# The source of the tensor engine's warm-up operand and the semaphore that releases the warm-up matmuls

A Trainium2 kernel in raw Bass, reviewed for correctness before it was run.

## The reference

~~~python
import numpy as np
import jax
import jax.numpy as jnp
def _softmax(x, axis=-1):
    return jax.nn.softmax(x, axis=axis)
def _gelu(x):
    return jax.nn.gelu(x, approximate=True)
def _silu(x):
    return jax.nn.silu(x)
def _sigmoid(x):
    return jax.nn.sigmoid(x)
def _layernorm(x, axis=-1, eps=1e-05):
    m = jnp.mean(x, axis=axis, keepdims=True)
    v = jnp.var(x, axis=axis, keepdims=True)
    return (x - m) / jnp.sqrt(v + eps)
def _scatter_add(tgt, idx, src, axis=0):
    return tgt.at[idx].add(src)
def _segment_sum(src, seg, n):
    return jax.ops.segment_sum(src, seg, n)
kernel_name = 'mk_adj_resnorm_d2_adj_r2_2b12ed'
def setup_inputs(seed: int=0):
    np.random.seed(seed)
    _w = jnp.asarray
    def _rec_inputs():
        import jax
        import jax.numpy as jnp
        _gk = jax.random.key(seed)
        x = -0.000929 + 1 * jax.random.normal(jax.random.fold_in(_gk, 1), (2048, 128), jnp.float32)
        _w = (1.0 + jnp.arange(2048, dtype=jnp.float32)) ** (-0.5)
        _w = _w / _w.mean()
        _pij = jnp.clip(0.000976562 * _w[:, None] * _w[None, :], 0.0, 1.0)
        _a = jax.random.uniform(jax.random.fold_in(_gk, 2), (2048, 2048)) < _pij
        _a = jnp.logical_or(_a, jnp.eye(2048, dtype=bool))
        _af = _a.astype(jnp.float32)
        _af = _af * jax.random.uniform(jax.random.fold_in(_gk, 3), (2048, 2048), jnp.float32, 0.05, 1)
        adj = _af
        return (x, adj)
    x, adj = _rec_inputs()
    def _L0_gnn_setup():
        import jax, jax.numpy as jnp
        import numpy as np
        N = 4096
        D = 128
        key = jax.random.key(seed)
        kx, ka, kw1, kw2 = jax.random.split(key, 4)
        x = jax.random.normal(kx, (N, D), dtype=jnp.float32)
        A = jax.random.uniform(ka, (N, N), dtype=jnp.float32)
        s = 0.05
        W1 = jax.random.normal(kw1, (D, D), dtype=jnp.float32) * s
        b1 = jnp.zeros((D,), dtype=jnp.float32)
        W2 = jax.random.normal(kw2, (D, D), dtype=jnp.float32) * s
        b2 = jnp.zeros((D,), dtype=jnp.float32)
        return {'x': x, 'A': A, 'W1': W1, 'b1': b1, 'W2': W2, 'b2': b2}
    _L0_gnn_all = _L0_gnn_setup()
    _L0_gnn_in = {k: v for k, v in _L0_gnn_all.items() if k in ('W1', 'b1', 'W2', 'b2')}
    del _L0_gnn_all
    def _L1_gnn_setup():
        import jax, jax.numpy as jnp
        import numpy as np
        N = 4096
        F_IN = 128
        FILTERS = 128
        EDGE_PROB = 0.004
        key = jax.random.key(seed)
        k_x, k_a, k_w1, k_w2, k_w3 = jax.random.split(key, 5)
        x = jax.random.normal(k_x, (N, F_IN), dtype=jnp.float32)
        A = (jax.random.uniform(k_a, (N, N)) < EDGE_PROB).astype(jnp.float32)
        scale = 1.0 / np.sqrt(F_IN)
        W1 = jax.random.normal(k_w1, (F_IN, FILTERS), dtype=jnp.float32) * scale
        W2 = jax.random.normal(k_w2, (F_IN, FILTERS), dtype=jnp.float32) * scale
        W3 = jax.random.normal(k_w3, (F_IN, FILTERS), dtype=jnp.float32) * scale
        return {'x': x, 'A': A, 'W1': W1, 'W2': W2, 'W3': W3}
    _L1_gnn_all = _L1_gnn_setup()
    _L1_gnn_in = {k: v for k, v in _L1_gnn_all.items() if k in ('W1', 'W2', 'W3')}
    del _L1_gnn_all
    return {'x': x, 'adj': adj, 'L0_gnn_W1': _L0_gnn_in['W1'], 'L0_gnn_b1': _L0_gnn_in['b1'], 'L0_gnn_W2': _L0_gnn_in['W2'], 'L0_gnn_b2': _L0_gnn_in['b2'], 'L1_gnn_W1': _L1_gnn_in['W1'], 'L1_gnn_W2': _L1_gnn_in['W2'], 'L1_gnn_W3': _L1_gnn_in['W3']}
def reference(x, adj, L0_gnn_W1, L0_gnn_b1, L0_gnn_W2, L0_gnn_b2, L1_gnn_W1, L1_gnn_W2, L1_gnn_W3):
    import jax
    import jax.numpy as jnp
    def _L0_gnn_ref(x, A, W1, b1, W2, b2):
        import jax, jax.numpy as jnp
        import numpy as np
        N = 4096
        D = 128
        h = jax.nn.relu(jnp.matmul(A, jnp.matmul(x, W1)) + b1)
        h = jax.nn.relu(jnp.matmul(A, jnp.matmul(h, W2)) + b2)
        return h
    def _L1_gnn_ref(x, A, W1, W2, W3):
        import jax, jax.numpy as jnp
        import numpy as np
        N = 4096
        F_IN = 128
        FILTERS = 128
        EDGE_PROB = 0.004
        A2 = A @ A
        A3 = A2 @ A
        f1 = A @ x @ W1
        f2 = A2 @ x @ W2
        f3 = A3 @ x @ W3
        return (f1 + f2 + f3) / 3.0
    x = _layernorm(x + _L0_gnn_ref(x, adj, L0_gnn_W1, L0_gnn_b1, L0_gnn_W2, L0_gnn_b2), axis=-1)
    x = _layernorm(x + _L1_gnn_ref(x, adj, L1_gnn_W1, L1_gnn_W2, L1_gnn_W3), axis=-1)
    return x
_drawn_inputs = setup_inputs
def setup_inputs(seed=0):
    import zlib
    import numpy as np
    out = dict(_drawn_inputs(seed))
    spreads = {'L0_gnn_b1': (0.0, 0.1), 'L0_gnn_b2': (0.0, 0.1)}
    factors = {}
    for name, (base, spread) in spreads.items():
        noise = np.random.default_rng([zlib.crc32(name.encode()), seed]).standard_normal(out[name].shape)
        drawn = base * np.exp(spread * noise) if base else spread * noise
        out[name] = jnp.asarray(drawn.astype(out[name].dtype))
    for name, factor in factors.items():
        out[name] = (out[name] * factor).astype(out[name].dtype)
    return out
~~~

## The kernel before

This version failed with a data race:

~~~text
RaceCondition: Single-core race (core 0)
WRITE(ident_64) without proper synchronization with prior op READ(ident_64) which is PE instruction #9, but this WRITE is only synchronized with PE instructions through #0.
Prior Instruction I-254 :  PE Matmult out=[dt.float32@turned_set:[[512, 128], [1, 128]]] in=[dt.float32@ident_64_set:[[128, 128], [1, 128]], dt.float32@ident_64_set:[[128, 128], [1, 128]]] start_tensor_calc=True stop_tensor_calc=True tile_size=(128, 128) tile_position=(0, 0) 
Current Instruction I-199 :  PL TensorScalarAffineSelect out=[dt.float32@ident_64_set:[[128, 128], [1, 128]]] in=[R[Pool_val_1065353216_200], dt.float32@ident_64_set:[[128, 128], [1, 128]]] base=0 pattern=[[-1, 128]] channel_multiplier=1 compare_op=AluOpType.not_equal fill_value=nan  update:S[ident_ready]++1
~~~

~~~python
from contextlib import ExitStack
import concourse.bass as bass
from concourse import mybir
P = 128
N = 2048
D = 128
TILES = N // P
CHUNK = 512
CHUNKS = N // CHUNK
TPC = CHUNK // P
GROUPS = 4
STREAMED = TILES // GROUPS - 1
BLOCKS = GROUPS * STREAMED
RING = 4
HOPS = 5
NORMED = (1, 4)
HALVES = 2
EPS = 1e-5
WIDE = TILES
X_GROUPS = ((0, 1), (1, 4), (4, 8), (8, 12), (12, 16))
WARM = 9
F32 = mybir.dt.float32
F32R = mybir.dt.float32r
ALU = mybir.AluOpType
ACT = mybir.ActivationFunctionType
W2, B1, B2 = 0, D, D + 1
V3 = B2 + 1
PARAMS = V3 + D
def tile_order(hop):
    if hop != 2:
        return [(hop, c, k) for c in range(CHUNKS) for k in range(TILES)]
    early = TILES - TPC
    order = [(hop, c, k) for c in (0, 1) for k in range(early)]
    order += [(hop, c, k) for c in (0, 1) for k in range(early, TILES)]
    return order + [(hop, c, k) for c in (2, 3) for k in range(TILES)]
def wide_after(hop, c):
    return {(2, 0): 9, (2, 1): 11}.get((hop, c), 7)
def all_steps():
    order = [step for hop in range(HOPS) for step in tile_order(hop)]
    after = {order.index((hop, c, TILES - 1)) + wide_after(hop, c): (hop, c, WIDE)
             for hop in (2, 3) for c in range(CHUNKS)}
    steps = []
    for at, step in enumerate(order):
        steps.append(step)
        if at in after:
            steps.append(after[at])
    return steps
STEPS = all_steps()
def streamed(k):
    return k % (STREAMED + 1) != STREAMED
def end_of(hop, c):
    return STEPS.index((hop, c, TILES - 1)) + 1
def post_step(hop, c):
    return end_of(hop, c) + (8 if (hop, c) == (2, 1) else 4)
BEFORE = [0]
for _, _, _k in STEPS:
    BEFORE.append(BEFORE[-1] + streamed(_k))
ITEMS = BEFORE[-1]
OVERHANG = 8
def chunk_ends(n):
    return [(hop, c) for hop in range(HOPS) for c in range(CHUNKS)
            if (hop, c) != (HOPS - 1, CHUNKS - 1) and BEFORE[end_of(hop, c)] + RING == n]
def posts(n, later):
    return [(hop, c) for hop in range(HOPS) for c in range(CHUNKS)
            if (hop, c) != (HOPS - 1, CHUNKS - 1) and BEFORE[post_step(hop, c)] + RING + later == n]
def graph_layers(nc: bass.Bass, a_t, lead_in, x_rows, params, lifts, out_rows):
    with ExitStack() as ctx:
        place = [2048]
        def sb(name, shape, dt=F32):
            at = place[0]
            size = 4
            for n in shape[1:]:
                size *= n
            place[0] += (size + 31) // 32 * 32
            return nc.alloc_sbuf_tensor_at(name, shape, dt, offset=at)
        def psum(name, shape, dt=F32):
            return ctx.enter_context(nc.psum_tensor(name, shape, dt))
        def sem(name):
            return ctx.enter_context(nc.semaphore(name))
        adj = sb("adj", [P, CHUNKS, BLOCKS, CHUNK])
        lead_blocks = range(BLOCKS - 5, BLOCKS)
        lead = nc.alloc_sbuf_tensor_at("lead", [P, 1 + TILES, D], F32, offset=place[0] - 5 * CHUNK * 4)
        resident_high = sb("resident_high", [P, CHUNKS, GROUPS, CHUNK], F32R)
        resident_raw = nc.alloc_sbuf_tensor_at("resident_raw", [P, CHUNKS, GROUPS, CHUNK], F32, offset=place[0])
        resident_low = sb("resident_low", [P, CHUNKS, GROUPS, CHUNK], F32R)
        ring_high = sb("ring_high", [P, RING, CHUNK], F32R)
        ring_low = sb("ring_low", [P, RING, CHUNK], F32R)
        operand_high = sb("operand_high", [P, 2, TILES, D], F32R)
        operand_low = sb("operand_low", [P, 2, TILES, D], F32R)
        nodes = sb("nodes", [P, TILES, D])
        chunk_t = sb("chunk_t", [P, CHUNK])
        par = sb("par", [P, PARAMS])
        lift_high = sb("lift_high", [P, 2, D], F32R)
        lift_raw = nc.alloc_sbuf_tensor_at("lift_raw", [P, 2, D], F32, offset=place[0])
        lift_low = sb("lift_low", [P, 2, D], F32R)
        ident = sb("ident", [P, P])
        stats = sb("stats", [P, TPC, 6])
        moments = sb("moments", [P, TPC, 2])
        variance = sb("variance", [P, TPC])
        neg_mean = sb("neg_mean", [P, TPC])
        exponent = sb("exponent", [P, TPC])
        rstd = sb("rstd", [P, TPC])
        shift = sb("shift", [P, TPC])
        filters = psum("filters", [P, CHUNKS, CHUNK])
        pair = psum("pair", [P, 2, CHUNK])
        turned = psum("turned", [P, TPC, D])
        weighted = psum("weighted", [P, TPC, D])
        adj_in = [[sem(f"adj_in{c}_{n}") for n in range(BLOCKS)] for c in range(CHUNKS)]
        resident_in = [[sem(f"resident_in{c}_{j}") for j in range(GROUPS)] for c in range(CHUNKS)]
        lead_sems = [sem(f"lead_in{g}") for g in range(len(X_GROUPS))]
        layer_0_in = sem("layer_0_in")
        x_in = sem("x_in")
        lifts_in = sem("lifts_in")
        layer_1_in = sem("layer_1_in")
        ident_zero = sem("ident_zero")
        ident_ready = sem("ident_ready")
        first_multiplied = sem("first_multiplied")
        high_ready = sem("high_ready")
        low_ready = sem("low_ready")
        high_used = sem("high_used")
        low_used = sem("low_used")
        resident_high_ready = sem("resident_high_ready")
        resident_low_ready = sem("resident_low_ready")
        lift_high_ready = sem("lift_high_ready")
        lift_low_ready = sem("lift_low_ready")
        chunk_summed = sem("chunk_summed")
        chunk_evacuated = sem("chunk_evacuated")
        post_multiplied = sem("post_multiplied")
        operand_high_ready = sem("operand_high_ready")
        operand_low_ready = sem("operand_low_ready")
        residual_added = sem("residual_added")
        stats_ready = sem("stats_ready")
        moments_ready = sem("moments_ready")
        variance_ready = sem("variance_ready")
        exponent_ready = sem("exponent_ready")
        rstd_ready = sem("rstd_ready")
        shift_ready = sem("shift_ready")
        normalised = sem("normalised")
        out_stored = sem("out_stored")
        block = ctx.enter_context(nc.Block())
        half_tiles = TPC // HALVES
        last_hop_groups = [slice(c * TPC, (c + 1) * TPC) for c in range(CHUNKS - 1)]
        last_hop_groups += [slice(t, t + half_tiles) for t in range(TILES - TPC, TILES, half_tiles)]
        last_banks = [weighted, turned]
        whole_groups = len(NORMED) * CHUNKS - 1
        def sums_of(hop, c):
            if hop in (0, 1, 4):
                return filters[:, c, :]
            if hop == 2:
                return filters[:, 3, :] if c == 2 else pair[:, c % 3, :]
            return pair[:, (c + 1) % 2, :]
        def operands(hop, c):
            return len(X_GROUPS) + hop * CHUNKS + c + 1
        def residuals(hop, c):
            return NORMED.index(hop) * CHUNKS + c + 1
        def x_bank(g):
            return turned if g % 2 else weighted
        @block.sync
        def _(sp):
            def load(c, k):
                j, i = k // (STREAMED + 1), k % (STREAMED + 1)
                if i < STREAMED:
                    n = j * STREAMED + i
                    if c == CHUNKS - 1 and n == lead_blocks[0]:
                        sp.wait_ge(first_multiplied, len(X_GROUPS))
                    sp.dma_start(adj[:, c, n, :], a_t[c, :, k, :]).then_inc(adj_in[c][n], 16)
                else:
                    sp.dma_start(resident_raw[:, c, j, :], a_t[c, :, k, :]).then_inc(resident_in[c][j], 16)
            def lead_part(g):
                first, last = X_GROUPS[g]
                part = slice(first + (g > 0), last + 1)
                sp.dma_start(lead[:, part, :], lead_in[:, part, :]).then_inc(lead_sems[g], 16)
            lead_part(0)
            for k in range(1, TILES):
                if k == 1:
                    lead_part(1)
                elif k % TPC == 2 and k // TPC + 2 < len(X_GROUPS):
                    lead_part(k // TPC + 2)
                elif k == TILES - TPC:
                    sp.dma_start(par[:, W2:V3], params[:, W2:V3]).then_inc(layer_0_in, 16)
                load(0, k)
            for c in range(1, CHUNKS):
                for k in range(TILES):
                    if streamed(k):
                        sp.wait_ge(adj_in[c - 1][k // (STREAMED + 1) * STREAMED + k % (STREAMED + 1)], 16)
                    load(c, k)
            sp.dma_start(nodes[:], x_rows[:]).then_inc(x_in, 16)
            sp.dma_start(lift_raw[:], lifts[:]).then_inc(lifts_in, 16)
            sp.dma_start(par[:, V3:], params[:, V3:]).then_inc(layer_1_in, 16)
            for n, tiles in enumerate(last_hop_groups):
                sp.wait_ge(normalised, CHUNKS + n + 1)
                sp.dma_start(out_rows[:, tiles, :], nodes[:, tiles, :]).then_inc(out_stored, 16)
            sp.wait_ge(out_stored, 16 * len(last_hop_groups))
        @block.gpsimd
        def _(pool):
            nc.gpsimd.memset(ident[:], 0.0).then_inc(ident_zero, 1)
            pool.wait_ge(ident_zero, 1)
            nc.gpsimd.affine_select(out=ident[:], in_=ident[:], compare_op=ALU.not_equal, fill=1.0, base=0,
                                    pattern=[[-1, P]], channel_multiplier=1).then_inc(ident_ready, 1)
            nc.gpsimd.memset(exponent[:], -0.5).then_inc(exponent_ready, 1)
            pool.wait_ge(exponent_ready, 1)
            def root(n, part):
                pool.wait_ge(variance_ready, n + 1)
                nc.gpsimd.tensor_tensor(rstd[:, part], variance[:, part], exponent[:, part], ALU.pow
                                        ).then_inc(rstd_ready, 1)
            for n in range(whole_groups):
                if n:
                    pool.wait_ge(normalised, n)
                root(n, slice(0, TPC))
                pool.wait_ge(rstd_ready, n + 1)
                nc.gpsimd.tensor_tensor(shift[:], neg_mean[:], rstd[:], ALU.mult).then_inc(shift_ready, 1)
            pool.wait_ge(normalised, whole_groups)
            for half in range(HALVES):
                root(whole_groups + half, slice(half * half_tiles, (half + 1) * half_tiles))
        @block.tensor
        def _(pe):
            def first_products(g):
                pe.wait_ge(lead_sems[g], 16)
                if g >= 2:
                    pe.wait_ge(operand_low_ready, g - 1)
                first, last = X_GROUPS[g]
                for t in range(first, last):
                    done = nc.tensor.matmul(x_bank(g)[:, t - first, :], lead[:, 1 + t, :], lead[:, 0, :],
                                            start=True, stop=True)
                done.then_inc(first_multiplied, 1)
            def bank_free(hop, c):
                if hop == 0 and c == 0:
                    pe.wait_ge(operand_low_ready, len(X_GROUPS))
                elif hop in (0, 2, 3) and c > 0:
                    pe.wait_ge(operand_low_ready, operands(hop, c - 1))
                elif hop in NORMED and c > 0:
                    pe.wait_ge(residual_added, residuals(hop, c - 1))
                elif hop == 2:
                    pe.wait_ge(residual_added, CHUNKS)
            def post(hop, c):
                pe.wait_ge(chunk_evacuated, hop * CHUNKS + c + 1)
                if (hop, c) == (3, 0):
                    pe.wait_ge(layer_1_in, 16)
                bank_free(hop, c)
                for t in range(TPC):
                    tile = chunk_t[:, t * P:(t + 1) * P]
                    if hop in (0, 3):
                        w = V3 if hop else W2
                        last = nc.tensor.matmul(weighted[:, t, :], tile, par[:, w:w + D], start=True, stop=True)
                    else:
                        last = nc.tensor.transpose(turned[:, t, :], tile, ident[:])
                last.then_inc(post_multiplied, 1)
            def tile_products(hop, c, k, n):
                j, i = k // (STREAMED + 1), k % (STREAMED + 1)
                if k == WIDE:
                    bank = filters[:, c, :]
                    y_high, y_low = lift_high[:, hop - 2, :], lift_low[:, hop - 2, :]
                    first, last = hop == 2, False
                    if (hop, c) == (2, 0):
                        pe.wait_ge(lift_low_ready, 1)
                else:
                    bank = sums_of(hop, c)
                    y_high, y_low = operand_high[:, hop % 2, k, :], operand_low[:, hop % 2, k, :]
                    first, last = k == 0 and hop != 4, k == TILES - 1
                if i < STREAMED:
                    a_high, a_low = ring_high[:, n % RING, :], ring_low[:, n % RING, :]
                    pe.wait_ge(high_ready, n + 1)
                else:
                    a_high, a_low = resident_high[:, c, j, :], resident_low[:, c, j, :]
                    if hop == 0:
                        pe.wait_ge(resident_high_ready, c * GROUPS + j + 1)
                nc.tensor.matmul(bank, y_low, a_high, start=first, stop=False)
                used = nc.tensor.matmul(bank, y_high, a_high, start=False, stop=False)
                if i < STREAMED:
                    used.then_inc(high_used, 1)
                    pe.wait_ge(low_ready, n + 1)
                elif hop == 0:
                    pe.wait_ge(resident_low_ready, c * GROUPS + j + 1)
                used = nc.tensor.matmul(bank, y_high, a_low, start=False, stop=last)
                if i < STREAMED:
                    used.then_inc(low_used, 1)
                if k == TILES - 1:
                    used.then_inc(chunk_summed, 1)
            pe.wait_ge(ident_zero, 1)
            for _ in range(WARM):
                nc.tensor.matmul(turned[:, 0, :], ident[:], ident[:], start=True, stop=True)
            n = 0
            for at, (hop, c, k) in enumerate(STEPS):
                for h in range(HOPS):
                    for chunk in range(CHUNKS):
                        if (h, chunk) != (HOPS - 1, CHUNKS - 1) and post_step(h, chunk) == at:
                            post(h, chunk)
                if hop == 0 and c == 0:
                    for g, (first, _) in enumerate(X_GROUPS):
                        if max(first - 2, 0) == k or (first == 1 and k == 0):
                            first_products(g)
                    for g, (first, _) in enumerate(X_GROUPS):
                        if first == k:
                            pe.wait_ge(operand_low_ready, g + 1)
                elif c == 0 and k % TPC == 0 and k != WIDE:
                    pe.wait_ge(operand_low_ready, operands(hop - 1, k // TPC))
                tile_products(hop, c, k, n)
                n += streamed(k)
            pe.wait_ge(residual_added, residuals(HOPS - 1, CHUNKS - 2))
            for half in range(HALVES):
                pe.wait_ge(chunk_evacuated, HOPS * CHUNKS + half)
                for t in range(half_tiles):
                    k = half * half_tiles + t
                    last = nc.tensor.transpose(last_banks[half][:, t, :], chunk_t[:, k * P:(k + 1) * P], ident[:])
                last.then_inc(post_multiplied, 1)
        @block.scalar
        def _(act):
            def evacuate(hop, c):
                act.wait_ge(chunk_summed, hop * CHUNKS + c + 1)
                if hop or c:
                    act.wait_ge(post_multiplied, hop * CHUNKS + c)
                sums = sums_of(hop, c)
                if hop < 2:
                    if (hop, c) == (0, 0):
                        act.wait_ge(layer_0_in, 16)
                    b = B2 if hop else B1
                    nc.scalar.activation(chunk_t[:], sums, ACT.Relu, bias=par[:, b:b + 1]).then_inc(chunk_evacuated, 1)
                elif hop < 4:
                    nc.scalar.activation(chunk_t[:], sums, ACT.Copy).then_inc(chunk_evacuated, 1)
                else:
                    nc.scalar.activation(chunk_t[:], sums, ACT.Copy, scale=1.0 / 3.0).then_inc(chunk_evacuated, 1)
            def operand_tiles(hop, c):
                part = slice(c * TPC, (c + 1) * TPC)
                if hop == 1:
                    act.wait_ge(normalised, c + 1)
                    source = nodes[:, part, :]
                else:
                    act.wait_ge(post_multiplied, hop * CHUNKS + c + 1)
                    source = turned[:] if hop == 2 else weighted[:]
                nc.scalar.activation(operand_high[:, (hop + 1) % 2, part, :], source, ACT.Copy
                                     ).then_inc(operand_high_ready, 1)
            def x_tiles(g):
                first, last = X_GROUPS[g]
                act.wait_ge(first_multiplied, g + 1)
                nc.scalar.activation(operand_high[:, 0, first:last, :], x_bank(g)[:, 0:last - first, :], ACT.Copy
                                     ).then_inc(operand_high_ready, 1)
            def norm_apply(hop, c):
                act.wait_ge(shift_ready, residuals(hop, c))
                for t in range(TPC):
                    tile = nodes[:, c * TPC + t, :]
                    last = nc.scalar.activation(tile, tile, ACT.Identity, bias=shift[:, t:t + 1],
                                                scale=rstd[:, t:t + 1])
                last.then_inc(normalised, 1)
            def visits(n):
                for hop, c in chunk_ends(n):
                    evacuate(hop, c)
                for hop, c in posts(n, 0):
                    if hop in (0, 2, 3):
                        operand_tiles(hop, c)
                for hop, c in posts(n, 5):
                    if hop in NORMED:
                        norm_apply(hop, c)
                for hop, c in posts(n, 6):
                    if hop == 1:
                        operand_tiles(hop, c)
            act.dma_start(adj[:, 0, 0, :], a_t[0, :, 0, :]).then_inc(adj_in[0][0], 16)
            n = 0
            for hop, c, k in STEPS:
                j, i = k // (STREAMED + 1), k % (STREAMED + 1)
                if hop == 0 and c == 0:
                    for g, (first, _) in enumerate(X_GROUPS):
                        if max(first - 1, 0) == k:
                            x_tiles(g)
                if (hop, c, k) == (1, 2, 0):
                    act.wait_ge(lifts_in, 16)
                    nc.scalar.activation(lift_high[:], lift_raw[:], ACT.Copy).then_inc(lift_high_ready, 1)
                if i < STREAMED:
                    visits(n)
                    if n >= RING:
                        act.wait_ge(high_used, n - RING + 1)
                        act.wait_ge(low_ready, n - RING + 1)
                    if k == WIDE:
                        act.wait_ge(chunk_summed, hop * CHUNKS + c + 1)
                        source = sums_of(hop, c)
                    else:
                        if hop == 0:
                            act.wait_ge(adj_in[c][j * STREAMED + i], 16)
                        source = adj[:, c, j * STREAMED + i, :]
                    nc.scalar.activation(ring_high[:, n % RING, :], source, ACT.Copy).then_inc(high_ready, 1)
                    n += 1
                elif hop == 0:
                    act.wait_ge(resident_in[c][j], 16)
                    nc.scalar.activation(resident_high[:, c, j, :], resident_raw[:, c, j, :], ACT.Copy
                                         ).then_inc(resident_high_ready, 1)
            for n in range(ITEMS, ITEMS + OVERHANG):
                visits(n)
            act.wait_ge(chunk_summed, HOPS * CHUNKS)
            act.wait_ge(post_multiplied, HOPS * CHUNKS - 1)
            for half in range(HALVES):
                part = slice(half * half_tiles * P, (half + 1) * half_tiles * P)
                nc.scalar.activation(chunk_t[:, part], filters[:, CHUNKS - 1, part], ACT.Copy, scale=1.0 / 3.0
                                     ).then_inc(chunk_evacuated, 1)
        @block.vector
        def _(dve):
            def residual(hop, c):
                group = nodes[:, c * TPC:(c + 1) * TPC, :]
                dve.wait_ge(post_multiplied, hop * CHUNKS + c + 1)
                if (hop, c) == (1, 0):
                    dve.wait_ge(x_in, 16)
                elif (hop, c) == (4, 0):
                    dve.wait_ge(normalised, CHUNKS)
                nc.vector.tensor_tensor(group, turned[:], group, ALU.add).then_inc(residual_added, 1)
            def norm_stats(tiles):
                for t, tile in enumerate(tiles):
                    last = nc.vector.bn_stats(stats[:, t, :], nodes[:, tile, :])
                last.then_inc(stats_ready, 1)
            def norm_moments(n, count, at=0):
                dve.wait_ge(stats_ready, n + 1)
                for t in range(count):
                    last = nc.vector.bn_aggr(moments[:, at + t, :], stats[:, t, :])
                last.then_inc(moments_ready, 1)
                dve.wait_ge(moments_ready, n + 1)
                if n:
                    dve.wait_ge(shift_ready, min(n, whole_groups))
                part = slice(at, at + count)
                nc.vector.tensor_scalar(neg_mean[:, part], moments[:, part, 0], -1.0, None, ALU.mult)
                nc.vector.tensor_scalar(variance[:, part], moments[:, part, 1], EPS, None, ALU.add
                                        ).then_inc(variance_ready, 1)
            def operand_tiles(hop, c):
                part = slice(c * TPC, (c + 1) * TPC)
                dve.wait_ge(operand_high_ready, operands(hop, c))
                high, low = operand_high[:, (hop + 1) % 2, part, :], operand_low[:, (hop + 1) % 2, part, :]
                source = {1: nodes[:, part, :], 2: turned[:]}.get(hop, weighted[:])
                nc.vector.tensor_tensor(low, source, high.bitcast(F32), ALU.subtract).then_inc(operand_low_ready, 1)
            def x_tiles(g):
                first, last = X_GROUPS[g]
                dve.wait_ge(operand_high_ready, g + 1)
                nc.vector.tensor_tensor(operand_low[:, 0, first:last, :], x_bank(g)[:, 0:last - first, :],
                                        operand_high[:, 0, first:last, :].bitcast(F32), ALU.subtract
                                        ).then_inc(operand_low_ready, 1)
            def visits(n):
                for hop, c in posts(n, 0):
                    if hop in NORMED:
                        residual(hop, c)
                for hop, c in posts(n, 1):
                    if hop in (0, 2, 3):
                        operand_tiles(hop, c)
                    else:
                        dve.wait_ge(residual_added, residuals(hop, c))
                        norm_stats(range(c * TPC, (c + 1) * TPC))
                for hop, c in posts(n, 2):
                    if hop in NORMED:
                        norm_moments(residuals(hop, c) - 1, TPC)
                for hop, c in posts(n, 7):
                    if hop == 1:
                        operand_tiles(hop, c)
            n = 0
            for hop, c, k in STEPS:
                j, i = k // (STREAMED + 1), k % (STREAMED + 1)
                if hop == 0 and c == 0:
                    for g, (first, _) in enumerate(X_GROUPS):
                        if max(first - 1, 0) == k:
                            x_tiles(g)
                if (hop, c, k) == (1, 2, 0):
                    dve.wait_ge(lift_high_ready, 1)
                    nc.vector.tensor_tensor(lift_low[:], lift_raw[:], lift_high[:].bitcast(F32), ALU.subtract
                                            ).then_inc(lift_low_ready, 1)
                if i < STREAMED:
                    visits(n)
                    if n >= RING:
                        dve.wait_ge(low_used, n - RING + 1)
                    dve.wait_ge(high_ready, n + 1)
                    source = sums_of(hop, c) if k == WIDE else adj[:, c, j * STREAMED + i, :]
                    nc.vector.tensor_tensor(ring_low[:, n % RING, :], source, ring_high[:, n % RING, :].bitcast(F32),
                                            ALU.subtract).then_inc(low_ready, 1)
                    n += 1
                elif hop == 0:
                    dve.wait_ge(resident_high_ready, c * GROUPS + j + 1)
                    nc.vector.tensor_tensor(resident_low[:, c, j, :], resident_raw[:, c, j, :],
                                            resident_high[:, c, j, :].bitcast(F32), ALU.subtract
                                            ).then_inc(resident_low_ready, 1)
            for n in range(ITEMS, ITEMS + OVERHANG):
                visits(n)
            groups = [range(t.start, t.stop) for t in last_hop_groups[-HALVES:]]
            for half, tiles in enumerate(groups):
                part = nodes[:, tiles.start:tiles.stop, :]
                dve.wait_ge(post_multiplied, HOPS * CHUNKS + half)
                nc.vector.tensor_tensor(part, last_banks[half][:, 0:half_tiles, :], part, ALU.add
                                        ).then_inc(residual_added, 1)
                dve.wait_ge(residual_added, residuals(HOPS - 1, CHUNKS - 1) + half)
                norm_stats(tiles)
                norm_moments(whole_groups + half, half_tiles, half * half_tiles)
            dve.wait_ge(normalised, whole_groups)
            for half, tiles in enumerate(groups):
                dve.wait_ge(rstd_ready, whole_groups + half + 1)
                for t, tile in enumerate(tiles):
                    t += half * half_tiles
                    last = nc.vector.tensor_scalar(nodes[:, tile, :], nodes[:, tile, :], moments[:, t, 0:1],
                                                   rstd[:, t:t + 1], ALU.subtract, ALU.mult)
                last.then_inc(normalised, 1)
def kernel(x, adj, L0_gnn_W1, L0_gnn_b1, L0_gnn_W2, L0_gnn_b2, L1_gnn_W1, L1_gnn_W2, L1_gnn_W3):
    import numpy as np
    import concourse.bacc as bacc
    from concourse.bass_utils import run_bass_kernel_spmd
    x, adj = np.asarray(x), np.asarray(adj)
    arrays = {
        "a_t": adj.reshape(CHUNKS, CHUNK, TILES, P).transpose(0, 3, 2, 1),
        "lead_in": np.concatenate([np.asarray(L0_gnn_W1)[:, None, :], x.T.reshape(D, TILES, P)], axis=1),
        "x_rows": x.reshape(TILES, P, D).transpose(1, 0, 2),
        "params": np.concatenate([np.asarray(L0_gnn_W2), np.asarray(L0_gnn_b1)[:, None],
                                  np.asarray(L0_gnn_b2)[:, None], np.asarray(L1_gnn_W3)], axis=1),
        "lifts": np.stack([np.asarray(L1_gnn_W1), np.asarray(L1_gnn_W2)], axis=1),
    }
    arrays = {name: np.ascontiguousarray(a) for name, a in arrays.items()}
    nc = bacc.Bacc("TRN2", target_bir_lowering=False, num_devices=1, dynamic_dma_scratch_size=1024)
    ins = [nc.dram_tensor(name, a.shape, F32, kind="ExternalInput").ap() for name, a in arrays.items()]
    out_rows = nc.dram_tensor("out_rows", (P, TILES, D), F32, kind="ExternalOutput").ap()
    graph_layers(nc, *ins, out_rows)
    r = run_bass_kernel_spmd(nc, [arrays], core_ids=[0])
    return np.asarray(r.results[0]["out_rows"]).transpose(1, 0, 2).reshape(N, D)
~~~

## The change

The nine warm-up matmuls should keep the tensor engine busy from the start without touching the identity matrix while GPSIMD is still building it. They now multiply a zeroed slice of `chunk_t`, a buffer that stays idle until the first chunk is evacuated. The vector engine zeroes that slice as its first instruction and releases the tensor engine through a new semaphore, `warm_ready`.

~~~diff
--- before.py
+++ after.py
@@ -111,8 +111,9 @@
         layer_0_in = sem("layer_0_in")
         x_in = sem("x_in")
         lifts_in = sem("lifts_in")
         layer_1_in = sem("layer_1_in")
+        warm_ready = sem("warm_ready")
         ident_zero = sem("ident_zero")
         ident_ready = sem("ident_ready")
         first_multiplied = sem("first_multiplied")
         high_ready = sem("high_ready")
@@ -275,11 +276,11 @@
                 if i < STREAMED:
                     used.then_inc(low_used, 1)
                 if k == TILES - 1:
                     used.then_inc(chunk_summed, 1)
-            pe.wait_ge(ident_zero, 1)
+            pe.wait_ge(warm_ready, 1)
             for _ in range(WARM):
-                nc.tensor.matmul(turned[:, 0, :], ident[:], ident[:], start=True, stop=True)
+                nc.tensor.matmul(turned[:, 0, :], chunk_t[:, 0:P], chunk_t[:, 0:P], start=True, stop=True)
             n = 0
             for at, (hop, c, k) in enumerate(STEPS):
                 for h in range(HOPS):
                     for chunk in range(CHUNKS):
@@ -443,8 +444,9 @@
                         norm_moments(residuals(hop, c) - 1, TPC)
                 for hop, c in posts(n, 7):
                     if hop == 1:
                         operand_tiles(hop, c)
+            nc.vector.memset(chunk_t[:, 0:P], 0.0).then_inc(warm_ready, 1)
             n = 0
             for hop, c, k in STEPS:
                 j, i = k // (STREAMED + 1), k % (STREAMED + 1)
                 if hop == 0 and c == 0:
~~~

## The check

The check is the build for the chip, then a run in the instruction-level simulator with its race detector on. The run must end, and the outputs must be finite and agree with the reference within bounds. The ways it can end:

A. it passes
B. a data race: two accesses to the same memory (SBUF, PSUM or DRAM) that nothing orders, a PSUM bank conflict among them
C. a semaphore race: a wait that different increments can meet, or an increment or clear that is not ordered with a wait and can change what the wait sees
D. deadlock or hang: instructions wait on each other for ever, whether the build finds the cycle, the simulator stops, or the run times out
E. NaN or inf turns up in an output or on the way
F. wrong values: finite, but they differ from the reference by more than the check allows
G. a read of memory that was never written or still holds another tile's data, or an access out of bounds
H. the build refuses the kernel: no space, an operand or instruction that the hardware rules do not allow, or a check of the builder such as low-precision accumulation
I. the chip stops the program with an error

## The review, before the run

**Warm-up operand.** `nc.vector.memset(chunk_t[:, 0:P], 0.0).then_inc(warm_ready, 1)` is the vector engine's first instruction and waits on nothing. PE holds at `pe.wait_ge(warm_ready, 1)`. One increment meets one wait, so there is no deadlock and no ambiguous count. The slice is [128, 128] fp32 and fully written before it is read.

**Reuse of `chunk_t`.** Its next writer is `evacuate(0, 0)` on ScalarE, behind `act.wait_ge(chunk_summed, hop * CHUNKS + c + 1)`. PE increments `chunk_summed` on the last matmul of chunk 0, after all nine warm-up matmuls. That orders the warm-up reads, and the memset through `warm_ready`, before the overwrite. Safe.

**Warm-up output.** `turned[:, 0, :]` is next written by `first_products(1)`, also on PE, with `start=True`. Nobody reads the warm-up result. Safe.

**The reported race.** `affine_select` rewrote `ident` while warm-up matmuls could still be reading it. Those reads are gone, so that pair no longer exists.

**Readers of `ident` that remain.** `nc.tensor.transpose(turned[:, t, :], tile, ident[:])` in `post` reads it for hops 1, 2 and 4, and the final half-chunk transposes read it too. Its writers are GPSIMD's memset (increments `ident_zero`) and `affine_select` (increments `ident_ready`).

The change removes the only PE wait on either semaphore. `ident_zero` is now waited on only by GPSIMD itself. `ident_ready` is created and incremented, and no engine waits on it anywhere in the code.

An indirect path could still order the two, so every other GPSIMD increment matters:
- `exponent_ready` is waited on only by GPSIMD.
- `rstd_ready` is waited on by GPSIMD, and by VectorE in the closing loop.
- `shift_ready` is waited on by ScalarE in `norm_apply` and by VectorE in `norm_moments` when `n > 0`.

The first transpose is `post(1, 0)`. Here `end_of(1, 0)` is 80 and `post_step(1, 0)` is 84.
- Before it, PE waits for `chunk_evacuated` >= 5, which comes from `evacuate(1, 0)` at ring item `BEFORE[80] + 4` = 64.
- ScalarE first waits on GPSIMD in `norm_apply(1, 0)`, at item `BEFORE[84] + 4 + 5` = 72, which is later.
- VectorE's `norm_moments(0)` skips the `shift_ready` wait because `n` is 0. `norm_moments(1)` belongs to chunk (1, 1), later still.
- `bank_free(1, 0)` matches no branch, so it adds no wait.
- PE's other waits up to this point are on DMA, ScalarE and VectorE semaphores, and none of those engines has yet observed GPSIMD.

GPSIMD's own first cross-engine wait, on `variance_ready`, depends on data produced after this transpose.

So PE reads `ident` with no synchronisation at all from GPSIMD's memset or `affine_select`. In simulated time GPSIMD finishes long before, and the values would be right. The earlier report, however, counts what an access is "synchronized with" by instruction number, so elapsed time does not excuse the pair. The Trainium skill's architecture overview says the same: engines run independently and synchronise only through semaphores. A `pe.wait_ge(ident_ready, 1)` before the first transpose would close this, at no cost by then.

**Other areas, untouched by the change.**
- The ring waits on `high_used`, `low_used` and `low_ready` keep the same counts.
- `lead` overlays the tail of `adj` and is guarded by `first_multiplied` >= 5.
- PSUM bank handoffs go through `operand_low_ready` and `residual_added` as before.
- One extra semaphore on roughly a hundred is below the 256 on the core, of which some are reserved.
- Numerics are unchanged, since zeros enter only the discarded warm-up.

**Least trusted place.** The transpose in `post` for hop 1, chunk 0, reading `ident` with no wait on `ident_ready`.

Chances: A 4%, B 91%, C 1%, D 1%, E 0.5%, F 1%, G 0.5%, H 0.5%, I 0.5%.

Forecast: B

## The result

The version failed with a data race.

~~~text
RaceCondition: Single-core race (core 0)
READ(ident_64) without proper synchronization with prior op WRITE(ident_64) which is Pool instruction #7, but this READ is only synchronized with Pool instructions through #4.
Prior Instruction I-199 :  PL TensorScalarAffineSelect out=[dt.float32@ident_64_set:[[128, 128], [1, 128]]] in=[R[Pool_val_1065353216_200], dt.float32@ident_64_set:[[128, 128], [1, 128]]] base=0 pattern=[[-1, 128]] channel_multiplier=1 compare_op=AluOpType.not_equal fill_value=nan  update:S[ident_ready]++1
Current Instruction I-723 :  PE Matmult wait:S[chunk_evacuated]>=5 out=[dt.float32@turned_set:[[512, 128], [1, 128]]] in=[dt.float32@ident_64_set:[[128, 128], [1, 128]], dt.float32@chunk_t_59_set:[[512, 128], [1, 128]]] start_tensor_calc=True stop_tensor_calc=True is_transpose=True tile_size=(128, 128) tile_position=(0, 0) 
~~~

## The repair

A later version passed the same check. Against the failing version:

~~~diff
--- before.py
+++ after.py
@@ -235,8 +235,12 @@
                     pe.wait_ge(residual_added, CHUNKS)
             def post(hop, c):
                 pe.wait_ge(chunk_evacuated, hop * CHUNKS + c + 1)
-                if (hop, c) == (3, 0):
+                if (hop, c) == (1, 0):
+                    pe.wait_ge(ident_ready, 1)
+                elif (hop, c) == (3, 0):
                     pe.wait_ge(layer_1_in, 16)
+                elif (hop, c) == (0, 0):
+                    pe.wait_ge(layer_0_in, 16)
                 bank_free(hop, c)
                 for t in range(TPC):
                     tile = chunk_t[:, t * P:(t + 1) * P]
~~~

## Why

**The fault.** The identity matrix has two writers, both on GPSIMD. `nc.gpsimd.memset(ident[:], 0.0).then_inc(ident_zero, 1)` zeroes it. After `pool.wait_ge(ident_zero, 1)`, the `affine_select` puts ones on the diagonal and increments `ident_ready`. The tensor engine reads it in `nc.tensor.transpose(turned[:, t, :], tile, ident[:])`. In the failing version no engine waits on `ident_ready`, and only GPSIMD waits on `ident_zero`.

**How the message arises.** The reader carries `wait:S[chunk_evacuated]>=5`. In `post`, the wait is for `hop * CHUNKS + c + 1`, and 1 * 4 + 0 + 1 = 5, so this is hop 1, chunk 0. That is the first `post` call to take the transpose branch, because hop 0 takes the matmul branch. The other operand is `chunk_t`, as in the code.

The wait on `chunk_evacuated` orders PE behind ScalarE and behind what ScalarE had itself waited for by then. ScalarE first waits on GPSIMD in `norm_apply(1, 0)`, at item 72, while it evacuates this chunk at item 64. VectorE's first waits on GPSIMD come later still.

No indirect path can exist. The increments that GPSIMD offers to other engines are `rstd_ready` and `shift_ready`. Both follow `variance_ready`, which follows `residual(1, 0)`, which waits for the `post_multiplied` increment of these same transposes. The detector therefore finds `affine_select`, Pool #7, beyond the #4 that PE is known to follow.

**Was the change the origin?** It cured the race first reported, since the warm-up matmuls no longer read `ident`. The missing wait is older. The removed `pe.wait_ge(ident_zero, 1)` is satisfied before `affine_select` runs, so it never ordered PE behind that write. It did order PE behind the memset, and that order was lost with it. The earlier run stopped at its own race before it could show this. Restoring the old wait would not have helped (not run).

**The repair.** The lines that cure it are `if (hop, c) == (1, 0):` and `pe.wait_ge(ident_ready, 1)`. The increment sits on `affine_select` itself, and `affine_select` runs after the memset, so both writes are covered. PE passes the wait before its first transpose. Every later reader of `ident`, the two final half-chunks included, follows on the same engine. This is a real ordering and does not merely quiet the tool.

The branch `elif (hop, c) == (0, 0):` with `pe.wait_ge(layer_0_in, 16)` has nothing to do with this fault. It guards `par`, which `post(0, 0)` reads. ScalarE already waits on `layer_0_in` before the activation that raises `chunk_evacuated` to 1, and PE waits for that. PE had gone through `post(0, 0)` in the failing run before it reached the reported transpose, and no race on `par` was reported. The change of `if` to `elif` for (3, 0) only rearranges the chain.

**Not settled.** Nothing shown says which instruction Pool #4 is. The repair was run only whole, so a version with the `ident_ready` wait alone is not run.

## On a chip

The ordering is missing on a chip too: the Trainium skill's architecture overview says that engines run in parallel and synchronise only through semaphores. If GPSIMD were late, the transposes would use an unfinished identity and give wrong numbers. By the code, `affine_select` is GPSIMD's second operation while the transpose comes after 84 steps of matmuls, so harm looks unlikely in practice; no chip run is shown.

## The review in hindsight

The review was right and named the exact access. The deciding step was to ask, once the old wait was gone, who waits on each of GPSIMD's semaphores. It found that `ident_ready` is "created and incremented, and no engine waits on it anywhere in the code". It then closed the indirect routes with item numbers, 64 for the evacuation against 72 for ScalarE's first wait on GPSIMD. It also declined to accept that GPSIMD finishes early in simulated time as an excuse.

One statement is loose. "The change removes the only PE wait on either semaphore" is true, but it reads as if the change opened the gap. The removed wait on `ident_zero` never covered `affine_select`, so the reported gap stood in the earlier version too; only the order behind the memset was newly lost. This does not affect the forecast. The finding of "no synchronisation at all from GPSIMD's memset or `affine_select`" is borne out by the report for `affine_select`; for the memset it rests on the code, since the report does not give the memset's number.

## What to carry to other kernels

When a change removes a reader or a wait to cure one race, list every remaining reader of that buffer and find the wait that orders each behind every write it depends on. A semaphore that is incremented and never waited on is a strong sign of a missing order. A detector that stops at the first race says nothing about the ones behind it, and a writer on another engine that finishes early in simulated time still needs a semaphore path to the reader.
